# A change to a kernel

A Trainium2 kernel in raw Bass. Each change is traced through the code before it is run; then its result is given, and at the end why.

## The inputs

From the reference program:

~~~python
kernel_name = 'mk_adj_preln_d2_adj_256_64c5e9'
_drawn_inputs = setup_inputs
def setup_inputs(seed: int = 0):
    np.random.seed(seed)
    _w = jnp.asarray
    def _rec_inputs():
        import jax
        import jax.numpy as jnp
        _gk = jax.random.key(seed)
        x = -0.0002928 + 1 * jax.random.normal(jax.random.fold_in(_gk, 1), (8, 2048, 256), jnp.float32)
        _w = (1.0 + jnp.arange(2048, dtype=jnp.float32)) ** -0.5
        _w = _w / _w.mean()
        _pij = jnp.clip(0.00195312 * _w[:, None] * _w[None, :], 0.0, 1.0)
        _a = jax.random.uniform(jax.random.fold_in(_gk, 2), (8, 2048, 2048)) < _pij
        adj = _a.astype(jnp.int32)
        return x, adj
    x, adj = _rec_inputs()
    def _L0_gnn_setup():
        import jax, jax.numpy as jnp
        import numpy as np
        NEG_INF = -1000000000.0
        LEAKY_SLOPE = 0.2
        key = jax.random.key(seed)
        k1, k2, k3, k4, k5 = jax.random.split(key, 5)
        B, N, F_in, F_out = (8, 2048, 256, 256)
        x = jax.random.normal(k1, (B, N, F_in), dtype=jnp.float32)
        adj = jax.random.randint(k2, (B, N, N), 0, 2, dtype=jnp.int32)
        W = jax.random.normal(k3, (F_out, F_in), dtype=jnp.float32) * 0.05
        a_src = jax.random.normal(k4, (F_out,), dtype=jnp.float32) * 0.05
        a_dst = jax.random.normal(k5, (F_out,), dtype=jnp.float32) * 0.05
        return {'x': x, 'adj': adj, 'W': W, 'a_src': a_src, 'a_dst': a_dst}
    _L0_gnn_all = _L0_gnn_setup()
    _L0_gnn_in = {k: v for k, v in _L0_gnn_all.items() if k in ('W', 'a_src', 'a_dst', )}
    del _L0_gnn_all
    def _L1_gnn_setup():
        import jax, jax.numpy as jnp
        import numpy as np
        NEG_INF = -9000000000000000.0
        ALPHA = 0.2
        key = jax.random.key(seed)
        k1, k2, k3, k4 = jax.random.split(key, 4)
        B, N, C_IN, C_OUT, H = (8, 2048, 256, 256, 4)
        node_feats = jax.random.normal(k1, (B, N, C_IN), dtype=jnp.float32)
        adj_matrix = jax.random.randint(k2, (B, N, N), 0, 2, dtype=jnp.int32)
        eye = jnp.eye(N, dtype=jnp.int32)[None]
        adj_matrix = jnp.maximum(adj_matrix, eye)
        W = jax.random.normal(k3, (C_OUT, C_IN), dtype=jnp.float32) * (1.414 / np.sqrt(C_IN))
        b = jnp.zeros((C_OUT,), dtype=jnp.float32)
        a = jax.random.normal(k4, (H, 2 * (C_OUT // H)), dtype=jnp.float32) * 0.1
        return {'node_feats': node_feats, 'adj_matrix': adj_matrix, 'W': W, 'b': b, 'a': a}
    _L1_gnn_all = _L1_gnn_setup()
    _L1_gnn_in = {k: v for k, v in _L1_gnn_all.items() if k in ('W', 'b', 'a', )}
    del _L1_gnn_all
    return {
        "x": x,
        "adj": adj,
        "L0_gnn_W": _L0_gnn_in["W"],
        "L0_gnn_a_src": _L0_gnn_in["a_src"],
        "L0_gnn_a_dst": _L0_gnn_in["a_dst"],
        "L1_gnn_W": _L1_gnn_in["W"],
        "L1_gnn_b": _L1_gnn_in["b"],
        "L1_gnn_a": _L1_gnn_in["a"],
    }
def setup_inputs(seed=0):
    import zlib
    import numpy as np
    out = dict(_drawn_inputs(seed))
    spreads = {'L1_gnn_b': (0.0, 0.1)}
    factors = {}
    for name, (base, spread) in spreads.items():
        noise = np.random.default_rng([zlib.crc32(name.encode()), seed]).standard_normal(out[name].shape)
        drawn = base * np.exp(spread * noise) if base else spread * noise
        out[name] = jnp.asarray(drawn.astype(out[name].dtype))
    for name, factor in factors.items():
        out[name] = (out[name] * factor).astype(out[name].dtype)
    return out
~~~

## The kernel

This version passes the check below. Parts that the changes do not touch are left out, as marked.

~~~python
import concourse.bass as bass
from concourse import mybir
from contextlib import ExitStack
def gat_two_layers(nc: bass.Bass, x_in: bass.AP, adj: bass.AP, W0: bass.AP, a0_src: bass.AP, a0_dst: bass.AP,
                   W1: bass.AP, b1: bass.AP, a1: bass.AP, out: bass.AP):
    fp32, bf16, fp16 = mybir.dt.float32, mybir.dt.bfloat16, mybir.dt.float16
    u8, i8, u32, fp8 = mybir.dt.uint8, mybir.dt.int8, mybir.dt.uint32, mybir.dt.float8e4
    ALU, ACT, AX = mybir.AluOpType, mybir.ActivationFunctionType, mybir.AxisListType
    B, N, F = x_in.shape
    P = 128
    KC = F // P
    NJ = N // P
    CH = 4
    NC = NJ // CH
    CI = CH * P
    H = a1.shape[0]
    C = F // H
# ... lines 18 to 23 left out
    JG = 4
    G = NJ // JG
    HG = H * G
    BRING = 4
    CRING = 2
    CG = HG - G
    LEAD = 3
    CF = C + 1
    NS, NN = 3 * CF, 2 * CF
    ROWS = 2
    MARK = 64.0
    LOW = 2.0 ** 11
    LEAKY = 0.2
    EPS = 1e-5
    TINY = 1.2e-38
    CHUNKS = B * NC
    XSLOTS = 2 * NC
    MSLOTS = NC + 2
    def order(do_a, do_b, do_m, do_l):
        events = []
        for h in range(H):
            last = h == H - 1
            a = [("A", G * h + i) for i in range(G)] if do_a else [None] * G
            g = [("G", h, i) for i in range(G)] if do_b else [None] * G
            m = [("M", h, i) for i in range(2)] if do_m else [None] * 2
            load = [("L", 1 + (h + ROWS) // CH, (h + ROWS) % CH)] if (do_m if h + ROWS < CH else do_l) else []
# ... lines 50 to 63 stand in the diff
            if e[0] == "A":
                if nxt and nxt[0] == "G":
                    out_order += [("C0", nxt[2])] if nxt[1] == 0 else []
# ... lines 67 to 75 stand in the diff
    NR = CRING
    ctx = ExitStack()
    with ctx:
        def sb(name, shape, dt=fp32):
            return ctx.enter_context(nc.sbuf_tensor(name, shape, dt))
# ... lines 81 to 87 left out
        AT_NUMA = AT_C + CRING * JG * CI
        AT_NUMS = AT_NUMA + CH * (F + 1) * 4
# ... lines 90 to 97 left out
        numA = part(AT_NUMA, CH * (F + 1) * 4, fp32).rearrange("p (k e) -> p k e", k=CH)
        numS = part(AT_NUMS, CH * NS * 4, fp32).rearrange("p (k e) -> p k e", k=CH)
        numN = part(AT_NUMN, CH * NN * 4, fp32).rearrange("p (k e) -> p k e", k=CH)
        S1 = part(0, NJ * E1 * 4, fp32).rearrange("p (j e) -> p j e", j=NJ)
# ... lines 102 to 104 left out
        split = part(AT_NUMS, CH * H * CF * 4, fp32).rearrange("p (j e) -> p j e", e=CF)
# ... lines 106 to 108 left out
        xb = sb("xb", [P, XSLOTS, CH, F])
        S0 = sb("S0", [P, NJ, E0])
        Sw = sb("Sw", [P, NJ, H, 3, CF], bf16)
        Sv = sb("Sv", [P, NJ, H, 2, CF], fp16)
# ... lines 113 to 117 left out
        bias = sb("bias", [P, E1])
        ident = sb("ident", [P, P])
        identb = sb("identb", [P, P], bf16)
# ... lines 121 to 136 stand in the diff
        scale = sb("scale", [P, H])
        scale_inv = sb("scale_inv", [P, H])
        d_part = [sb("d_part0", [P, 1]), sb("d_part1", [P, H])]
# ... lines 140 to 148 left out
        alone = sb("alone", [P, NC, CH])
        denA = sb("denA", [P, CH])
        denB = sb("denB", [P, CH])
        accA = pb("accA", [P, CH, 512])
        accB = pb("accB", [P, 3, 512])
        misc_ps = pb("misc_ps", [P, 512])
# ... lines 155 to 166 stand in the diff
        def heads_view(L, col):
            if L == 0:
                return S0[:, :, F + col:F + col + 1]
            return S1.rearrange("p j (h e) -> p j h e", h=H)[:, :, :, C + col]
        def layer_index(ph, L):
            return 2 * ph if L == 0 else 2 * ph - 1
        def misc_before(kind, ph):
            first = 3 + NC
# ... lines 175 to 194 left out
        def wait(eng, s, value):
            if not isinstance(value, int) or value > 0:
                eng.wait_ge(s, value)
        def wait_alone(eng, s, value):
            wait(eng, s, value)
            eng.sem_inc(S["passed"], 1)
# ... lines 201 to 203 left out
                steps("A", STEP_A, 0, c)
# ... lines 205 to 207 left out
                    steps("AB", STEP_AB, ph, c)
            features("AB", B - 1)
            with eng.Fori(0, NC - 2) as c:
                steps("AB", STEP_AB, B - 1, c)
            steps("AB", STEP_AB_NEXT_LAST, B - 1, NC - 2)
            steps("AB", STEP_AB_LAST, B - 1, NC - 1)
            features("B", B)
            with eng.Fori(0, NC) as c:
                steps("B", STEP_B, B, c)
# ... lines 217 to 253 left out
        def _(pool):
            adj_view = adj.rearrange("b (q r p) n -> (b q) r p n", r=CH, p=P)
            def load_adj(q, r):
# ... lines 257 to 262 stand in the diff
                load_adj(0, r)
            pool.memset(half[:, :], 0.5)
            pool.memset(minus_half[:, :], -0.5)
            pool.memset(minus_one[:, :], -1.0)
# ... lines 267 to 274 left out
            last.then_inc(S["consts"], 1)
            pool.wait_ge(S["bound"], 1)
            pool.tensor_tensor(w_norm[:, :], w_norm[:, :], half[:, 0:KC], ALU.pow).then_inc(S["bound"], 1)
            pool.wait_ge(S["bound"], 4)
            pool.tensor_tensor(scale[:, :], scale_inv[:, :], minus_one[:, 0:H], ALU.pow).then_inc(S["bound"], 1)
            for r in range(ROWS, CH):
# ... lines 281 to 365 stand in the diff
                        xs = xb[:, (n + NC) % XSLOTS, :, h * C:(h + 1) * C]
                        ns, nn = numS[:, :, 0:CF], numN[:, :, 0:CF]
# ... lines 368 to 373 stand in the diff
                        done(0)
                        pool.tensor_tensor(nn, nn, low, ALU.add)
                        pool.tensor_tensor(ns, ns, numS[:, :, 2 * CF:3 * CF], ALU.add).then_inc(S["b_sum"], 1)
# ... lines 377 to 381 left out
                        pool.tensor_tensor(ns, ns, nn, ALU.add).then_inc(S["b_sum"], 1)
                        done(3)
                        pool.tensor_scalar(denB[:, :], ns[:, :, C], TINY, None, ALU.max).then_inc(S["b_sum"], 1)
# ... lines 385 to 392 left out
                        pool.tensor_tensor(xs, xs, ns[:, :, 0:C], ALU.add).then_inc(S["x2_ready"], 1)
# ... lines 394 to 397 left out
        def _(act):
            act.sem_inc(S["a_moved"], 1)
            act.sem_inc(S["b_moved"], 1)
# ... lines 401 to 427 left out
            def move_rb(misc, unit):
                act.wait_ge(S["misc_done"], misc + 1)
                nc.scalar.activation(Rb[:, unit, :], misc_ps[:, :], ACT.Copy).then_inc(S["misc_used"], 1)
            for r in range(CH):
                for half_ in range(2):
                    move_mask(0, r, half_)
# ... lines 434 to 444 stand in the diff
                    act.wait_ge(S["yt_turned"], f + 1)
                    wait(act, S["feat_done"], CH * (f - 1))
                    for k in range(KC):
                        nc.scalar.activation(yT[:, s, k, :], accA[:, k, :], ACT.Copy,
# ... lines 449 to 458 stand in the diff
                    nc.scalar.activation(v[L][:, :, :], dd[L][:, :, :], ACT.Exp, scale=LEAKY)\
                        .then_inc(S["exp_ready"], 1)
                    if L == 1:
                        nc.scalar.activation(wv[:, :, :], dd[1][:, :, :], ACT.Exp)
                    nc.scalar.activation(w[L][:, :, :], dd[L][:, :, :], ACT.Exp, scale=1 - LEAKY)
                    col = slice(H, H + 1) if L == 0 else slice(0, H)
                    nc.scalar.activation(R[:, :, col], ss[L][:, :, :], ACT.Exp, scale=-(1 - LEAKY))\
# ... lines 466 to 471 stand in the diff
                    norm(1, 0)
                    move_yt(1, 0)
                    wait(act, S["x1_ready"], NC * ph + 1)
                    norm(1, 1)
                    for t in range(1, NC):
# ... lines 477 to 479 left out
                        elif kind == "AB":
                            norm(0, 0)
                if kind == "A":
                    norm(0, 0)
                if kind == "B":
# ... lines 485 to 490 stand in the diff
                move_yt(0, 1)
                norm(0, 2)
# ... lines 493 to 496 left out
                norm(0, 3)
                move_features(1)
                if kind == "AB":
# ... lines 500 to 512 stand in the diff
                first_r = True
                def compare(i):
                    h, g, slot = i // G, i % G, i % CRING
                    if g == 0:
                        act.wait_ge(S["misc_used"], rb_for(kind, ph, c, h))
                    skipped = 0 if i - CRING >= G else G
                    act.wait_ge(S["n_ready"], HG * (n - NC) + (NR + i - CRING + 1 - skipped))
                    for jj in range(JG):
                        last = nc.scalar.activation(cmp[:, slot, jj, :], Rb[:, h, :], ACT.Sign,
                                                    bias=w[1][:, JG * g + jj, h:h + 1], scale=-1.0)
                    last.then_inc(S["c_ready"], 1)
                for e in events:
# ... lines 525 to 533 left out
                            act.wait_ge(S["tile_ready"], NJ * n + NJ)
# ... lines 535 to 540 left out
                    elif e[0] == "G":
                        i = G * e[1] + e[2] + LEAD
                        if G <= i < HG:
                            compare(i)
# ... lines 545 to 552 stand in the diff
                        h = e[1]
                        act.wait_ge(S["bits_free"], HG * (n - NC) + (BRING + G * h + G))
                        act.wait_ge(S["x2_ready"], H * (n - NC) + (h + 1))
# ... lines 556 to 562 left out
        def _(pe):
# ... lines 564 to 608 left out
            def features(kind, ph):
                def turn_y(L, t):
                    f, s = NC * layer_index(ph, L) + t, t % 2
                    wait(pe, S["yt_ready"], 2 * f)
                    for k in range(CH):
                        pe.wait_ge(S["y_ready"], CH * f + (k + 1))
# ... lines 615 to 617 left out
                    last.then_inc(S["yt_turned"], 1)
                def feats(L, t):
# ... lines 620 to 627 stand in the diff
                        last.then_inc(S["feat_done"], 1)
                def turn_max(L):
                    i, m = layer_index(ph, L), misc_before_layer(kind, ph, L)
                    pe.wait_ge(S["chain"], 4 * i + 1)
                    wait(pe, S["misc_used"], m)
                    wait(pe, S["mask_ready"], turned_before(kind, ph))
# ... lines 634 to 637 left out
                def mean(L):
# ... lines 639 to 673 left out
                if kind == "AB":
                    first_r(1, (2, 3))
                feats(0, 3)
# ... lines 677 to 683 stand in the diff
                turned = 2 * CH * CHUNKS if kind == "B" else 2 * CH * n + 2 * CH
                first_r = True
                for e in events:
                    if e[0] == "A":
# ... lines 688 to 693 stand in the diff
                                                    S0[:, j, 0:F + 1], start=j == 0, stop=j == NJ - 1)
# ... lines 695 to 704 stand in the diff
                            j = JG * g + jj
                            for k in range(CH):
# ... lines 707 to 729 left out
        def _(dve):
            dve.sem_inc(S["tile_free"], RING)
            dve.sem_inc(S["bits_free"], BRING)
            dve.sem_inc(S["n_ready"], NR)
            dve.wait_ge(S["w_loaded"], 16 * (6 + 2 * H))
            nc.vector.tensor_tensor(squares, Wn[:, 1, :, :], Wn[:, 1, :, :], ALU.mult).then_inc(S["setup"], 1)
# ... lines 736 to 738 left out
            nc.vector.tensor_reduce(w_norm[:, :], squares, AX.X, ALU.add).then_inc(S["bound"], 1)
            dve.wait_ge(S["bound"], 2)
            nc.vector.scalar_tensor_tensor(out=f_bound[:, :], in0=w_norm[:, :], scalar=float(F) ** 0.5,
                                           in1=b_abs[:, :], op0=ALU.mult, op1=ALU.add).then_inc(S["bound"], 1)
            dve.wait_ge(S["prep_t"], 4 * KC + 2)
            nc.vector.tensor_reduce(scale_inv[:, :], accA[:, 3, 0:F].rearrange("p (h c) -> p h c", h=H),
                                    AX.X, ALU.max).then_inc(S["setup"], 1)
# ... lines 746 to 777 stand in the diff
                    if L == 0 and kind == "AB":
                        dve.wait_ge(S["misc_done"], misc_before_layer(kind, ph, 1) + 2)
                    nc.vector.tensor_reduce(ysums[:, :], ysum[:, L, :, :], AX.X, ALU.add).then_inc(S["chain"], 1)
                def shifted(L):
# ... lines 782 to 788 left out
                    nc.vector.tensor_tensor(ss[L][:, :, :], heads_view(L, 1), dmax_b, ALU.add).then_inc(S["chain"], 1)
# ... lines 790 to 793 left out
                    if L == 0:
                        nc.vector.tensor_scalar(mean_h[0][:, :], misc_ps[:, 0:E0], 1.0 / N, None, ALU.mult)\
                            .then_inc(S["misc_used"], 1)
                    else:
                        nc.vector.memset(heads_view(1, 0), 1.0)
                        nc.vector.scalar_tensor_tensor(out=mean_h[1][:, :], in0=misc_ps[:, 0:E1], scalar=1.0 / N,
                                                       in1=bias[:, :], op0=ALU.mult, op1=ALU.add)\
# ... lines 801 to 807 stand in the diff
                        nc.vector.tensor_copy(S0[:, js, F:F + 1], v[0][:, js, :]).then_inc(S["hv_ready"], 1)
                def split_features(t):
                    js = slice(CH * t, CH * t + CH)
                    i = NC * (ph - 1) + t
                    raw = S1[:, js, :].rearrange("p j (h e) -> p (j h) e", h=H)[:, :, 0:CF]
                    parts = Sw[:, js, :, :, :].rearrange("p j h a e -> p (j h) a e")
                    if t == 0:
                        dve.wait_ge(S["misc_used"], misc_before_layer(kind, ph, 1) + 2)
                        dve.wait_ge(S["exp_ready"], 4 * ph)
                        dve.wait_ge(S["x2_ready"], H * NC * (ph - 1) + 1)
                    else:
                        dve.wait_ge(S["sw_ready"], i)
                    ws = wv[:, js, :].rearrange("p j h -> p (j h)").unsqueeze(2)
                    nc.vector.tensor_tensor(split, raw, ws.to_broadcast([P, CH * H, CF]), ALU.mult)\
                        .then_inc(S["s_made"], 1)
                    dve.wait_ge(S["s_made"], i + 1)
                    nc.vector.tensor_copy(parts[:, :, 0, :], split).then_inc(S["s_chain"], 1)
                    dve.wait_ge(S["s_chain"], 3 * i + 1)
                    nc.vector.tensor_tensor(split, split, parts[:, :, 0, :], ALU.subtract).then_inc(S["s_chain"], 1)
                    dve.wait_ge(S["s_chain"], 3 * i + 2)
                    nc.vector.tensor_copy(parts[:, :, 1, :], split).then_inc(S["s_chain"], 1)
# ... lines 829 to 863 stand in the diff
                for e in vector_order(events):
                    if e[0] == "A":
                        j = e[1]
                        if j == 0:
                            dve.wait_ge(S["misc_used"], rb_for(kind, ph, c, H if kind != "A" else 0))
                            dve.wait_ge(S["mask_ready"], 2 * CH * n + 2 * CH)
                        if j % 2 == 0:
                            dve.wait_ge(S["tile_free"], NJ * n + (j + 2))
# ... lines 872 to 877 stand in the diff
                            first_compare = False
                            dve.wait_ge(S["misc_used"], rb_for(kind, ph, c, 0))
                            dve.wait_ge(S["sv_ready"], NC * ph)
# ... lines 881 to 886 left out
                    slot = g % BRING
# ... lines 888 to 918 left out
~~~

## The check

Each version is built for the chip and then run in the instruction-level simulator with its race detector on. The run must end, and the outputs must be finite and agree with the reference within bounds. A version can fail by a data race, a semaphore race, a deadlock, NaN or inf, wrong values, a read of memory that it has not written, or a refusal by the build. The simulator fills memory that was never written with NaN and refuses most reads of bytes that still belong to an earlier tile. The race detector takes semaphore waits and drains, with what follows from them, as order. Queue order serves between TensorE's matmuls and transposes, except in the row-tile case below; on another engine it does not order a compute instruction's write after an earlier compute instruction's read, whatever the distance. It also counts as data races, when nothing orders them, two engines on one PSUM bank and 32-partition quadrant, reads included; two matmuls from different row tiles of one tiling mode into one bank and quadrant; and two Pool instructions in which different Q7 cores both read or both write the same 16 partitions, the cores being counted from each operand's start partition. A wait on an engine's compute instruction covers its earlier compute instructions. Most reads of SBUF or PSUM bytes last written under another tensor's name are refused, padding included.

## Change 1, to the kernel above

~~~diff
--- before.py
+++ after.py
@@ -50,14 +50,15 @@
             r = [("R", h)] if do_b else []
             ra = [("R", H)] if do_a and last else []
             ea = [("EA",)] if do_a and last else []
+            x1 = [("X1",)] if do_a and last else []
             eb = [("EB", h)] if do_b else []
             if not last:
                 events += [a[0], a[1], g[0], m[0], g[1], a[2], m[1]] + load + [g[2], a[3]] + r + [g[3]] + eb
             else:
-                events += [a[0], a[1], m[0], g[0], a[2], m[1]] + load + [g[1], a[3]] + ea + r + [g[2]] + ra + [g[3]] + eb
+                events += [a[0], a[1], m[0], g[0], a[2], m[1]] + load + [g[1], a[3]] + ea + r + [g[2]] + ra + [g[3]] + x1 + eb
         return [e for e in events if e]
     def vector_order(events):
-        work = [e for e in events if e[0] in "AG"]
+        work = [e for e in events if e[0] in ("A", "G", "X1")]
         out_order = []
         for i, e in enumerate(work):
             nxt = work[i + 1] if i + 1 < len(work) else None
@@ -67,9 +68,13 @@
                     out_order += [("N", nxt[1], nxt[2]), e, ("S", nxt[1], nxt[2])]
                 else:
                     out_order += [e]
+            elif e[0] == "X1":
+                out_order += [e]
             elif ("N", e[1], e[2]) not in out_order:
                 out_order += [("C0", e[2])] if e[1] == 0 else []
                 out_order += [("N", e[1], e[2]), ("S", e[1], e[2])]
+            if e[0] == "G" and e[1:] == (0, 0):
+                out_order += [("MEAN",)]
         return out_order
     STEP_A, STEP_AB, STEP_B = order(1, 0, 1, 1), order(1, 1, 1, 1), order(0, 1, 0, 0)
     STEP_AB_NEXT_LAST, STEP_AB_LAST = order(1, 1, 1, 0), order(1, 1, 0, 0)
@@ -121,16 +126,16 @@
         mean_h = [sb("mean_h0", [P, E0]), sb("mean_h1", [P, E1])]
         ysum = sb("ysum", [P, 2, KC, NC])
         ysums = sb("ysums", [P, KC])
-        stats = sb("stats", [P, 2, CH, 6])
-        mv = sb("mv", [P, 2, CH, 2])
-        var_eps = sb("var_eps", [P, 2, CH])
-        neg_mean = sb("neg_mean", [P, 2, CH])
+        stats = sb("stats", [P, 3, CH, 6])
+        mv = sb("mv", [P, 3, CH, 2])
+        var_eps = sb("var_eps", [P, 3, CH])
+        neg_mean = sb("neg_mean", [P, 3, CH])
         half = sb("half", [P, CH])
         minus_half = sb("minus_half", [P, CH])
         minus_one = sb("minus_one", [P, CH])
         alone_now = sb("alone_now", [P, CH])
-        rstd = sb("rstd", [P, 2, CH])
-        shift = sb("shift", [P, 2, CH])
+        rstd = sb("rstd", [P, 2, NC, CH])
+        shift = sb("shift", [P, 2, NC, CH])
         w_norm = sb("w_norm", [P, KC])
         b_abs = sb("b_abs", [P, KC])
         f_bound = sb("f_bound", [P, KC])
@@ -155,12 +160,13 @@
         turn_ps = misc_ps[:, :].bitcast(bf16).rearrange("p (j i) -> p j i", j=8)
         S_AT = ((0, 0), (0, NS), (1, 0), (2, 0))
         N_AT = ((1, NS), (1, NS + NN), (2, NS), (2, NS + NN))
-        names = """w_loaded consts prep_t prep_e bound x_loaded0 x_loaded1 x_loaded2 x_loaded3 adj0 adj1
-            stats_done mv_ready ve_ready rstd_ready norm_ready y_ready yt_turned yt_ready feat_done feat_moved
-            chain exp_ready scaled hv_ready s_made s_chain n_chain sw_ready sv_ready misc_done misc_used
-            tile_ready tile_free c_ready c0_ready n_ready bits_ready bits_free mask_turned mask_ready
-            a_moved a_den a_quot a_mean x1_ready mean_made mean_added b_moved b_sum b_den x2_ready
-            out_done r_now passed setup""".split()
+        names = """w_loaded consts prep_t prep_e bound setup x_loaded0 x_loaded1 x_loaded2 x_loaded3 adj0 adj1
+            stats_done0 stats_done1 mv_ready0 mv_ready1 ve_ready0 ve_ready1 rstd_ready0 rstd_ready1
+            norm_ready0 norm_ready1 y_ready yt_turned yt_ready feat_done feat_moved0 feat_moved1
+            chain exp_ready scaled hv_ready hv_late s_made s_chain n_made n_high n_rest sw_ready sv_ready
+            misc_done misc_used tile_ready tile_free c_ready c0_ready n_ready bits_ready bits_free
+            mask_turned mask_ready a_moved a_den a_rec a_sum x1_ready mean_added b_moved b_sum b_den x2_ready
+            out_done r_now passed""".split()
         S = {n: sem(n) for n in names}
         x_loaded = [S[f"x_loaded{t}"] for t in range(NC)]
         adj_loaded = [S[f"adj{r}"] for r in range(ROWS)]
@@ -257,6 +263,7 @@
                 wait(pool, S["mask_turned"], 2 * CH * q + 2 * (r - ROWS + 1))
                 pool.dma_start(adj_rows[:, r % ROWS, :], adj_view[q, r, :, :]).then_inc(adj_loaded[r % ROWS], 16)
             pool.sem_inc(S["x1_ready"], 1)
+            pool.sem_inc(S["norm_ready1"], 1)
             pool.sem_inc(S["x2_ready"], 1)
             pool.memset(a_cols[:, :, :], 0.0).then_inc(S["consts"], 1)
             for r in range(ROWS):
@@ -281,85 +288,57 @@
                 load_adj(0, r)
             for r in range(ROWS):
                 load_adj(1, r)
+            def norm(L, n, slot, place):
+                mv_ready, ve_ready = S[f"mv_ready{L}"], S[f"ve_ready{L}"]
+                rstd_ready, norm_ready = S[f"rstd_ready{L}"], S[f"norm_ready{L}"]
+                if L == 0:
+                    wait_alone(pool, norm_ready, n - 1)
+                wait_alone(pool, mv_ready, n + 1)
+                pool.tensor_scalar(var_eps[:, slot, :], mv[:, slot, :, 1], EPS, None, ALU.add)
+                pool.tensor_scalar(neg_mean[:, slot, :], mv[:, slot, :, 0], -1.0, None, ALU.mult)\
+                    .then_inc(ve_ready, 1)
+                pool.wait_ge(ve_ready, n + 1)
+                pool.tensor_tensor(rstd[:, L, place, :], var_eps[:, slot, :], minus_half[:, :], ALU.pow)\
+                    .then_inc(rstd_ready, 1)
+                pool.wait_ge(rstd_ready, n + 1)
+                pool.tensor_tensor(shift[:, L, place, :], rstd[:, L, place, :], neg_mean[:, slot, :], ALU.mult)\
+                    .then_inc(norm_ready, 1)
             def features(kind, ph):
-                for L in {"A": (0,), "AB": (1, 0), "B": (1,)}[kind]:
-                    first = NC * layer_index(ph, L)
+                if kind == "A":
                     for t in range(NC):
-                        f, s = first + t, t % 2
-                        pool.wait_ge(S["mv_ready"], f + 1)
-                        wait_alone(pool, S["y_ready"], CH * (f - 1))
-                        pool.tensor_scalar(var_eps[:, s, :], mv[:, s, :, 1], EPS, None, ALU.add)
-                        pool.tensor_scalar(neg_mean[:, s, :], mv[:, s, :, 0], -1.0, None, ALU.mult)\
-                            .then_inc(S["ve_ready"], 1)
-                        pool.wait_ge(S["ve_ready"], f + 1)
-                        pool.tensor_tensor(rstd[:, s, :], var_eps[:, s, :], minus_half[:, :], ALU.pow)\
-                            .then_inc(S["rstd_ready"], 1)
-                        pool.wait_ge(S["rstd_ready"], f + 1)
-                        pool.tensor_tensor(shift[:, s, :], rstd[:, s, :], neg_mean[:, s, :], ALU.mult)\
-                            .then_inc(S["norm_ready"], 1)
-                if kind == "A":
+                        norm(0, t, t % 2, t)
                     return
+                if kind == "AB":
+                    for t in range(NC - 1):
+                        norm(0, NC * ph + t, t % 2, t)
                 wait_alone(pool, S["exp_ready"], 4 * ph)
                 pool.tensor_tensor(v[1][:, :, :], v[1][:, :, :],
                                    scale[:, :].unsqueeze(1).to_broadcast([P, NJ, H]), ALU.mult)
                 pool.tensor_tensor(Rs[:, :, :], R[:, :, 0:H],
                                    scale_inv[:, :].unsqueeze(1).to_broadcast([P, NJ, H]), ALU.mult)\
                     .then_inc(S["scaled"], 1)
+                if kind == "AB":
+                    norm(0, NC * ph + (NC - 1), (NC - 1) % 2, NC - 1)
                 wait_alone(pool, S["scaled"], ph)
+                def raw_of(t):
+                    return S1[:, CH * t:CH * t + CH, :].rearrange("p j (h e) -> p (j h) e", h=H)[:, :, 0:CF]
+                def rest(t):
+                    high = Sv[:, CH * t:CH * t + CH, :, 0, :].rearrange("p j h e -> p (j h) e")
+                    wait_alone(pool, S["n_high"], NC * (ph - 1) + (t + 1))
+                    pool.tensor_tensor(raw_of(t), raw_of(t), high, ALU.subtract).then_inc(S["n_rest"], 1)
                 for t in range(NC):
-                    js = slice(CH * t, CH * t + CH)
-                    i = NC * (ph - 1) + t
-                    raw = S1[:, js, :].rearrange("p j (h e) -> p (j h) e", h=H)[:, :, 0:CF]
-                    parts = Sv[:, js, :, :, :].rearrange("p j h a e -> p (j h) a e")
-                    wait_alone(pool, S["s_made"], i + 1)
-                    vs = v[1][:, js, :].rearrange("p j h -> p (j h)").unsqueeze(2)
-                    pool.tensor_tensor(raw, raw, vs.to_broadcast([P, CH * H, CF]), ALU.mult)\
-                        .then_inc(S["n_chain"], 1)
-                    wait_alone(pool, S["n_chain"], 3 * i + 1)
-                    pool.tensor_copy(parts[:, :, 0, :], raw).then_inc(S["n_chain"], 1)
-                    wait_alone(pool, S["n_chain"], 3 * i + 2)
-                    pool.tensor_tensor(raw, raw, parts[:, :, 0, :], ALU.subtract).then_inc(S["n_chain"], 1)
-                    wait_alone(pool, S["n_chain"], 3 * i + 3)
-                    pool.tensor_scalar(parts[:, :, 1, :], raw, LOW, None, ALU.mult).then_inc(S["sv_ready"], 1)
+                    wait_alone(pool, S["s_made"], NC * (ph - 1) + (t + 1))
+                    vs = v[1][:, CH * t:CH * t + CH, :].rearrange("p j h -> p (j h)").unsqueeze(2)
+                    pool.tensor_tensor(raw_of(t), raw_of(t), vs.to_broadcast([P, CH * H, CF]), ALU.mult)\
+                        .then_inc(S["n_made"], 1)
+                    if t:
+                        rest(t - 1)
+                rest(NC - 1)
             def steps(kind, events, ph, c):
                 n = ph * NC + c
-                if kind != "A":
-                    x1 = xb[:, (n + NC) % XSLOTS, :, :].rearrange("p k (h c) -> p k h c", h=H)
-                    prod = numA[:, :, 0:F].rearrange("p k (h c) -> p k h c", h=H)
-                    mean = mean_h[1][:, :].rearrange("p (h e) -> p h e", h=H)[:, :, 0:C]
-                    wait_alone(pool, S["sw_ready"], NC * ph)
-                    for k in range(CH):
-                        last = pool.tensor_tensor(prod[:, k, :, :], mean,
-                                                  alone[:, c, k:k + 1].unsqueeze(2).to_broadcast([P, H, C]), ALU.mult)
-                    last.then_inc(S["mean_made"], 1)
-                    wait_alone(pool, S["mean_made"], n - (NC - 1))
-                    for k in range(CH):
-                        last = pool.tensor_tensor(x1[:, k, :, :], x1[:, k, :, :], prod[:, k, :, :], ALU.add)
-                    last.then_inc(S["mean_added"], 1)
-                    wait_alone(pool, S["mean_added"], n - (NC - 1))
                 for e in events:
-                    if e[0] == "EA":
-                        xs = xb[:, n % XSLOTS, :, :]
-                        wait_alone(pool, S["a_moved"], n + 2)
-                        pool.tensor_scalar(alone_now[:, :], numA[:, :, F], 0.0, None, ALU.is_equal)
-                        pool.tensor_scalar(denA[:, :], numA[:, :, F], TINY, None, ALU.max).then_inc(S["a_den"], 1)
-                        wait_alone(pool, S["a_den"], 2 * n + 1)
-                        pool.tensor_copy(alone[:, c, :], alone_now[:, :])
-                        pool.tensor_tensor(denA[:, :], denA[:, :], minus_one[:, :], ALU.pow)\
-                            .then_inc(S["a_den"], 1)
-                        pool.wait_ge(S["a_den"], 2 * n + 2)
-                        pool.tensor_tensor(numA[:, :, 0:F], numA[:, :, 0:F],
-                                           denA[:, :].unsqueeze(2).to_broadcast([P, CH, F]), ALU.mult)\
-                            .then_inc(S["a_quot"], 1)
-                        pool.wait_ge(S["a_quot"], n + 1)
-                        pool.tensor_tensor(xs, xs, numA[:, :, 0:F], ALU.add).then_inc(S["a_mean"], 1)
-                        wait_alone(pool, S["a_mean"], 2 * n + 1)
-                        for k in range(CH):
-                            last = pool.tensor_tensor(numA[:, k, 0:F], mean_h[0][:, 0:F],
-                                                      alone_now[:, k:k + 1].to_broadcast([P, F]), ALU.mult)
-                        last.then_inc(S["a_mean"], 1)
-                        wait_alone(pool, S["a_mean"], 2 * n + 2)
-                        pool.tensor_tensor(xs, xs, numA[:, :, 0:F], ALU.add).then_inc(S["x1_ready"], 1)
+                    if e[0] == "X1":
+                        norm(1, n, 2, c)
                     elif e[0] == "EB":
                         h = e[1]
                         g = H * (n - NC) + h
@@ -368,6 +347,8 @@
                         def done(i):
                             wait_alone(pool, S["b_sum"], 6 * g + (i + 1))
                         wait_alone(pool, S["b_moved"], g + 2)
+                        if h == 0:
+                            wait_alone(pool, S["mean_added"], n - (NC - 1))
                         low = numN[:, :, CF:2 * CF]
                         pool.tensor_scalar(low, low, 1 / LOW, None, ALU.mult)
                         pool.tensor_tensor(ns, ns, numS[:, :, CF:2 * CF], ALU.add).then_inc(S["b_sum"], 1)
@@ -434,11 +415,11 @@
             def features(kind, ph):
                 def norm(L, t):
                     f, s = NC * layer_index(ph, L) + t, t % 2
-                    act.wait_ge(S["norm_ready"], f + 1)
+                    act.wait_ge(S[f"norm_ready{L}"], NC * (ph - L) + (t + 1 + L))
                     wait(act, S["yt_turned"], f - 1)
                     for k in range(CH):
                         nc.scalar.activation(y[:, s, k, :], xb[:, (NC * (ph - L) + t) % XSLOTS, k, :], ACT.Relu,
-                                             bias=shift[:, s, k:k + 1], scale=rstd[:, s, k:k + 1])\
+                                             bias=shift[:, L, t, k:k + 1], scale=rstd[:, L, t, k:k + 1])\
                             .then_inc(S["y_ready"], 1)
                 def move_yt(L, t):
                     f, s = NC * layer_index(ph, L) + t, t % 2
@@ -449,10 +430,9 @@
                                              accum_out=ysum[:, L, k, t:t + 1]).then_inc(S["yt_ready"], 1)
                 def move_features(t):
                     for k in range(CH):
-                        g = CH * (NC * layer_index(ph, 0) + t) + k
-                        act.wait_ge(S["feat_done"], g + 1)
+                        act.wait_ge(S["feat_done"], CH * (NC * layer_index(ph, 0) + t) + (k + 1))
                         nc.scalar.activation(S0[:, CH * t + k, :], accA[:, 2 + k % 2, 0:E0], ACT.Copy)\
-                            .then_inc(S["feat_moved"], 1)
+                            .then_inc(S["feat_moved0"], 1)
                 def exps(L):
                     i = layer_index(ph, L)
                     act.wait_ge(S["chain"], 4 * i + 4)
@@ -466,6 +446,16 @@
                         .then_inc(S["exp_ready"], 1)
                     act.wait_ge(S["exp_ready"], 2 * i + 2)
                     nc.scalar.activation(R_now[:, :, col], R[:, 0:CH, col], ACT.Copy).then_inc(S["r_now"], 1)
+                def high(t):
+                    act.wait_ge(S["n_made"], NC * (ph - 1) + (t + 1))
+                    nc.scalar.activation(Sv[:, CH * t:CH * t + CH, :, 0, :].rearrange("p j h e -> p (j h) e"),
+                                         S1[:, CH * t:CH * t + CH, :].rearrange("p j (h e) -> p (j h) e", h=H)[:, :, 0:CF],
+                                         ACT.Copy).then_inc(S["n_high"], 1)
+                def low(t):
+                    act.wait_ge(S["n_rest"], NC * (ph - 1) + (t + 1))
+                    nc.scalar.activation(Sv[:, CH * t:CH * t + CH, :, 1, :].rearrange("p j h e -> p (j h) e"),
+                                         S1[:, CH * t:CH * t + CH, :].rearrange("p j (h e) -> p (j h) e", h=H)[:, :, 0:CF],
+                                         ACT.Copy, scale=LOW).then_inc(S["sv_ready"], 1)
                 m1, m0 = misc_before_layer(kind, ph, 1) + 2, misc_before_layer(kind, ph, 0) + 2
                 if kind != "A":
                     wait(act, S["n_ready"], NR + HG * (NC * ph - NC))
@@ -485,6 +475,11 @@
                     exps(1)
                     for unit in range(H):
                         move_rb(m1 + unit, unit)
+                    high(0)
+                    for t in range(1, NC):
+                        high(t)
+                        low(t - 1)
+                    low(NC - 1)
                     return
                 move_yt(0, 0)
                 norm(0, 1)
@@ -500,13 +495,29 @@
                     move_rb(m1, 0)
                     move_rb(m1 + 1, 1)
                 move_yt(0, 3)
+                if kind == "AB":
+                    high(0)
                 move_features(2)
                 if kind == "AB":
                     move_rb(m1 + 2, 2)
                     move_rb(m1 + 3, 3)
+                    high(1)
                 move_features(3)
+                if kind == "AB":
+                    low(0)
                 exps(0)
                 move_rb(m0, H)
+                for t in range(NC // 2, NC):
+                    for j in range(CH * t, CH * t + CH):
+                        nc.scalar.activation(S0[:, j, 0:F], S0[:, j, 0:F], ACT.Copy, scale=v[0][:, j, :])
+                    js = slice(CH * t, CH * t + CH)
+                    nc.scalar.activation(S0[:, js, F:F + 1], v[0][:, js, :], ACT.Copy).then_inc(S["hv_late"], 1)
+                if kind == "AB":
+                    high(2)
+                    low(1)
+                    high(3)
+                    low(2)
+                    low(3)
             def steps(kind, events, ph, c):
                 n = ph * NC + c
                 misc = misc_before_step(kind, ph, c)
@@ -545,8 +556,6 @@
                     elif e[0] == "EA":
                         act.wait_ge(S["tile_free"], NJ * n + (RING + NJ))
                         act.wait_ge(S["x1_ready"], n + 1)
-                        if kind != "A":
-                            act.wait_ge(S["mean_added"], n - (NC - 1))
                         nc.scalar.activation(numA[:, :, :], accA[:, :, 0:F + 1], ACT.Copy)\
                             .then_inc(S["a_moved"], 1)
                     elif e[0] == "EB":
@@ -620,8 +629,10 @@
                     f, s = NC * layer_index(ph, L) + t, t % 2
                     pe.wait_ge(S["yt_ready"], 2 * f + 2)
                     for k in range(CH):
-                        g = CH * f + k
-                        wait(pe, S["feat_moved"], g - 1)
+                        if L == 0 and kind == "AB" and CH * t + k < 2:
+                            pe.wait_ge(S["feat_moved1"], CH * NC * ph + (k - 1))
+                        elif CH * t + k >= 2:
+                            pe.wait_ge(S[f"feat_moved{L}"], CH * NC * (ph - L) + (CH * t + k - 1))
                         for kc in range(KC):
                             last = nc.tensor.matmul(accA[:, 2 + k % 2, 0:COLS[L]], yT[:, s, kc, k * P:(k + 1) * P],
                                                     WT[L][:, kc, :], start=kc == 0, stop=kc == KC - 1)
@@ -677,7 +688,6 @@
                 turn_max(0)
                 mean(0)
                 first_r(0, (H,))
-                wait_alone(pe, S["hv_ready"], NC * ph + NC)
             def steps(kind, events, ph, c):
                 n = ph * NC + c
                 misc = misc_before_step(kind, ph, c)
@@ -688,6 +698,11 @@
                         j = e[1]
                         if j == 0:
                             pe.wait_ge(S["a_moved"], n + 1)
+                        if j % CH == 0:
+                            t = j // CH
+                            early = t < NC // 2
+                            wait_alone(pe, S["hv_ready" if early else "hv_late"],
+                                       NC // 2 * ph + (t + 1 - (0 if early else NC // 2)))
                         pe.wait_ge(S["tile_ready"], NJ * n + (j + 1))
                         for k in range(CH):
                             last = nc.tensor.matmul(accA[:, k, 0:F + 1], tiles[:, j % RING, k * P:(k + 1) * P],
@@ -695,10 +710,10 @@
                         last.then_inc(S["tile_free"], 1)
                     elif e[0] == "G":
                         h, g = e[1:]
+                        if h == 0:
+                            wait_alone(pe, S["sw_ready"], NC * (ph - 1) + (g + 1))
+                            wait_alone(pe, S["sv_ready"], NC * (ph - 1) + (g + 1))
                         if g == 0:
-                            if h == 0:
-                                pe.wait_ge(S["sw_ready"], NC * ph)
-                                pe.wait_ge(S["sv_ready"], NC * ph)
                             pe.wait_ge(S["b_moved"], H * (n - NC) + (h + 1))
                         wait_alone(pe, S["bits_ready"], HG * (n - NC) + (G * h + g + 1))
                         for jj in range(JG):
@@ -746,32 +761,28 @@
             dve.wait_ge(S["setup"], 3)
             nc.vector.tensor_scalar(scale_inv[:, :], scale_inv[:, :], 1.0, 2.0 ** -14, ALU.max, ALU.mult)\
                 .then_inc(S["bound"], 1)
+            def mean_variance(L, n, slot, used):
+                wait_alone(dve, S[f"norm_ready{L}"], used)
+                for k in range(CH):
+                    last = nc.vector.bn_stats(stats[:, slot, k, :], xb[:, n % XSLOTS, k, :])
+                last.then_inc(S[f"stats_done{L}"], 1)
+                wait_alone(dve, S[f"stats_done{L}"], n + 1)
+                for k in range(CH):
+                    last = nc.vector.bn_aggr(mv[:, slot, k, :], stats[:, slot, k, :])
+                last.then_inc(S[f"mv_ready{L}"], 1)
             def features(kind, ph):
-                def statistics(L, t):
-                    f, s = NC * layer_index(ph, L) + t, t % 2
-                    b = ph - L
-                    xs = xb[:, (NC * b + t) % XSLOTS, :, :]
-                    if L == 0:
-                        dve.wait_ge(x_loaded[t], 16 * b + 16)
-                    else:
-                        dve.wait_ge(S["x1_ready"], NC * b + (t + 2))
-                    wait_alone(dve, S["norm_ready"], f - 1)
-                    for k in range(CH):
-                        last = nc.vector.bn_stats(stats[:, s, k, :], xs[:, k, :])
-                    last.then_inc(S["stats_done"], 1)
-                    wait_alone(dve, S["stats_done"], f + 1)
-                    for k in range(CH):
-                        last = nc.vector.bn_aggr(mv[:, s, k, :], stats[:, s, k, :])
-                    last.then_inc(S["mv_ready"], 1)
+                def statistics0(t):
+                    dve.wait_ge(x_loaded[t], 16 * ph + 16)
+                    mean_variance(0, NC * ph + t, t % 2, NC * ph + t - 1)
                 def move_features(t):
                     for k in range(CH):
                         g = CH * (NC * layer_index(ph, 1) + t) + k
                         dve.wait_ge(S["feat_done"], g + 1)
                         nc.vector.tensor_tensor(S1[:, CH * t + k, :], accA[:, 2 + k % 2, 0:E1], bias[:, :], ALU.add)\
-                            .then_inc(S["feat_moved"], 1)
+                            .then_inc(S["feat_moved1"], 1)
                 def maxima(L):
                     first = NC * layer_index(ph, L)
-                    dve.wait_ge(S["feat_moved"], CH * (first + NC))
+                    dve.wait_ge(S[f"feat_moved{L}"], CH * NC * (ph - L + 1))
                     nc.vector.tensor_reduce(d_part[L][:, :], heads_view(L, 0).rearrange("p j h -> p h j"),
                                             AX.X, ALU.max).then_inc(S["chain"], 1)
                     dve.wait_ge(S["yt_ready"], 2 * (first + NC))
@@ -801,7 +812,7 @@
                             .then_inc(S["misc_used"], 1)
                 def scale_features():
                     dve.wait_ge(S["exp_ready"], 4 * ph + 1)
-                    for t in range(NC):
+                    for t in range(NC // 2):
                         for j in range(CH * t, CH * t + CH):
                             nc.vector.tensor_scalar(S0[:, j, 0:F], S0[:, j, 0:F], v[0][:, j, :], None, ALU.mult)
                         js = slice(CH * t, CH * t + CH)
@@ -829,35 +840,35 @@
                     dve.wait_ge(S["s_chain"], 3 * i + 3)
                     nc.vector.tensor_tensor(parts[:, :, 2, :], split, parts[:, :, 1, :], ALU.subtract)\
                         .then_inc(S["sw_ready"], 1)
-                if kind != "A":
+                both = kind == "AB"
+                if kind == "A":
                     for t in range(NC):
-                        statistics(1, t)
+                        statistics0(t)
+                else:
+                    if both:
+                        statistics0(0)
+                        statistics0(1)
                     move_features(0)
-                    if kind == "AB":
-                        statistics(0, 0)
                     move_features(1)
-                    if kind == "AB":
-                        statistics(0, 1)
+                    if both:
+                        statistics0(2)
                     move_features(2)
                     move_features(3)
                     maxima(1)
-                    if kind == "AB":
-                        statistics(0, 2)
                     shifted(1)
-                    if kind == "AB":
-                        statistics(0, 3)
-                    for t in range(NC if kind == "B" else 2):
-                        split_features(t)
-                else:
-                    for t in range(NC):
-                        statistics(0, t)
+                    split_features(0)
+                    if both:
+                        statistics0(3)
+                    split_features(1)
+                    split_features(2)
+                    if not both:
+                        split_features(3)
                 if kind != "B":
                     maxima(0)
                     shifted(0)
                     scale_features()
-                if kind == "AB":
-                    for t in range(2, NC):
-                        split_features(t)
+                if both:
+                    split_features(3)
             def steps(kind, events, ph, c):
                 n = ph * NC + c
                 first_compare = True
@@ -872,6 +883,40 @@
                         nc.vector.scalar_tensor_tensor(out=tiles[:, j % RING, :], in0=Rb[:, H, :],
                                                        scalar=w[0][:, j, :], in1=mask[:, n % MSLOTS, j, :],
                                                        op0=ALU.max, op1=ALU.mult).then_inc(S["tile_ready"], 1)
+                        continue
+                    if e[0] == "MEAN":
+                        for k in range(CH):
+                            xk = xb[:, (n + NC) % XSLOTS, k, :].rearrange("p (h c) -> p h c", h=H)
+                            last = nc.vector.scalar_tensor_tensor(
+                                out=xk, in0=mean_h[1][:, :].rearrange("p (h e) -> p h e", h=H)[:, :, 0:C],
+                                scalar=alone[:, c, k:k + 1], in1=xk, op0=ALU.mult, op1=ALU.add)
+                        last.then_inc(S["mean_added"], 1)
+                        continue
+                    if e[0] == "X1":
+                        if kind != "A":
+                            dve.wait_ge(S["mean_added"], n - (NC - 1))
+                        dve.wait_ge(S["a_moved"], n + 2)
+                        nc.vector.tensor_scalar(alone_now[:, :], numA[:, :, F], 0.0, None, ALU.is_equal)
+                        nc.vector.tensor_scalar(alone[:, c, :], numA[:, :, F], 0.0, None, ALU.is_equal)
+                        nc.vector.tensor_scalar(denA[:, :], numA[:, :, F], TINY, None, ALU.max)\
+                            .then_inc(S["a_den"], 1)
+                        dve.wait_ge(S["a_den"], n + 1)
+                        nc.vector.reciprocal(denA[:, :], denA[:, :]).then_inc(S["a_rec"], 1)
+                        xs = xb[:, n % XSLOTS, :, :]
+                        for k in range(CH):
+                            last = nc.vector.scalar_tensor_tensor(
+                                out=xs[:, k, :], in0=mean_h[0][:, 0:F], scalar=alone_now[:, k:k + 1],
+                                in1=xs[:, k, :], op0=ALU.mult, op1=ALU.add)
+                        last.then_inc(S["a_sum"], 1)
+                        dve.wait_ge(S["a_rec"], n + 1)
+                        dve.wait_ge(S["a_sum"], n + 1)
+                        for k in range(CH):
+                            last = nc.vector.scalar_tensor_tensor(
+                                out=xs[:, k, :], in0=numA[:, k, 0:F], scalar=denA[:, k:k + 1],
+                                in1=xs[:, k, :], op0=ALU.mult, op1=ALU.add)
+                        last.then_inc(S["x1_ready"], 1)
+                        dve.wait_ge(S["x1_ready"], n + 2)
+                        mean_variance(1, n, 2, n + 1)
                         continue
                     if e[0] == "C0":
                         if first_compare:
~~~

### Trace

1. Hunks in order.
 - `order`, `vector_order`: new events X1 (end of last head, before EB) and MEAN (after G(0,0)).
 - Buffers: `stats/mv/var_eps/neg_mean` gain slot 2; `rstd/shift` become [P,2,NC,CH]. Semaphores are split per layer.
 - Pool: `norm` helper, EA removed, `rest`, extra `mean_added` wait in EB; one initial increment of `norm_ready1`.
 - Act: new `norm` counts, `high`/`low` write Sv, half of the S0 scaling; one EA wait removed.
 - PE: new `feat_moved0/1`, `hv_ready/hv_late` and per-g `sw_ready/sv_ready` waits.
 - DVE: `mean_variance`, reordered features, MEAN and X1.

2. Event lists. In a last head the DVE work is A…, G(3,3), X1. An A followed by X1 falls into `else: [e]`. MEAN follows N/S of G(0,0), once per step, and only where G exists. The string test `e[0] in "AG"` becomes a tuple, so "X1" is matched properly. EA was already a tag that PE and DVE ignored, so another unknown tag falls through the printed chains.

3. Layer-1 counters. Does `mean_variance(1, n, 2, n + 1)` pass at n=0? Pool's `sem_inc(S["norm_ready1"], 1)` gives 1, and the wait wants 1. Norm n leaves n+2, so trip n+1 wants n+2 and gets it. Act wants `NC*(ph-1)+t+2`, which is norm index NC(ph-1)+t. Pool's slot-2 scratch has no own wait for L=1, but `mv_ready1` n+1 follows DVE's wait on norm n-1, which orders the overwrite.

4. Layer-0 counters. Slot t%2, wait n-1, meaning norm n-2 finished: 0 or less skips at n=0,1, then 1, 2. Pool waits the same. Place t of `rstd` is reread by Act only in features; the next phase's write follows `mv_ready0`, which follows DVE's X1 wait on `a_moved`, which Act issues after those reads.

5. X1 on DVE. `a_moved` starts at 1, EA(n) makes n+2, and X1 waits n+2. `denA`, `alone_now` and `alone` are covered by `a_den` n+1; the reciprocal by `a_rec`; the first xs pass by `a_sum`; bn_stats by `x1_ready` n+2. EA(n+1) waits `x1_ready` n+2 before rewriting numA. The largest reciprocal is 1/1.2e-38, about 8.3e37, finite, and multiplies zero numerators.

6. `x1_ready` now has two incrementers, Pool's initial 1 and DVE. Can DVE's first increment meet EA(0)'s wait for 1? X1(0) waits for `a_moved` 2, which EA(0) gives, so only Pool's increment can release EA(0), and DVE's comes after it.

7. MEAN. It updates `xb[(n+NC)%8]`, which X1 wrote one phase before and which DVE already waited on. Act's norm(1,t) reads precede through y_ready, PE and feat_done. `mean_h[1]` is settled by `misc_used` in split_features(0). X1 overwrites `alone[:, c]` only after `mean_added` n-3. Pool's EB h=0 waits the same count. The operand `scalar=alone[:, c, k:k+1]` puts a loop register into a pointer scalar's address. The printed old code used such an offset only in a broadcast tensor operand; the Trainium skill does not say whether the builder takes it as a scalar.

8. Lost order through Pool. `norm_ready` formerly came after Pool's last EB; now norm_ready1 precedes it, so Act's norm(1,0) may overlap Pool reading numS/numN. Does y share those bytes? The layout of y is left out. `split` starts at AT_NUMS and holds 4*4*65*4 = 4160 bytes, and it is live in AB while y and yT hold layer 0, so y cannot lie there. Act keeps explicit waits `n_ready` before norm(1,0) and `x1_ready` NC*ph+1 before norm(1,1), which fits y meeting cmp and numA. The printed lines show no collision.

9. Features liveness, AB. DVE does statistics0(0),(1), the layer-1 moves, shifted(1), split(0), then statistics0(3). Pool's norm(0,3) follows `exp_ready` 4ph. Act's norm(0,3) is printed after the left-out lines 493–496; since move_rb(m1,0) follows it and needs layer-1 exps, exps(1) must stand in those lines, ahead of norm(0,3). So nothing circles there.

10. Sv pipeline, tile by tile. Pool does mult0, mult1, rest0, mult2, rest1, mult3, rest2, rest3. Act does high0, high1, low0, exps(0), late scaling, high2, low1, high3, low2, low3. rest0 needs high0; low0 needs rest0, after mult1; low1 needs rest1, after mult2; high3 needs mult3, after DVE's split(3), which follows scale_features and thus exps(0). Every arrow points backward in each list. In B the order is high0, high1, low0, high2, low1, high3, low2, low3, also feasible.

11. Sv and S1 hazards. Previous PE reads of Sv end before `x2_ready` in split(0), and `n_made` follows `s_made`. `rest` waits n_high, `low` waits n_rest, and sv_ready of low(t) covers high(t). PE's group g reads j=4g..4g+3, which is tile t=g, after count NC(ph-1)+g+1. S1's bytes are reused by compares only after DVE's retained `sv_ready` NC*ph in C0.

12. Act scaling of S0. Same-engine reads need a wait: move_features is covered by `chain` 4i+4, since maxima waited all of `feat_moved0`; `v[0]` by the `exp_ready` 2i+2 wait inside exps. A [P,1] scale pointer is allowed on ScalarE. The F column's readers in maxima and shifted precede `chain`. PE waits hv_ready 2ph+1, 2ph+2, then hv_late 2ph+1, 2ph+2: two increments per phase each.

13. accA banks 2,3. Layer 1 indices 0,1 have no feat_moved wait, yet yt_ready follows Act after EA's read. Layer 0 in AB wants feat_moved1 16ph-1 and 16ph, exactly the last two layer-1 moves. Later indices want i-1 of their own layer. PE's first A matmuls wait hv_ready, which follows exps(0) and so all moves.

14. X1 liveness. EA needs only tiles and earlier compares; DVE issues S(3,3) before X1, and Pool's X1 precedes EB(3), which nothing in X1 needs. Act's EB(3) wants x2 of head 2, issued earlier.

15. Space grows by under 1 KiB per partition; the total cannot be formed.

16. Weighing: no fault follows from the printed lines. The riskiest new access is Act's early y write beside Pool's EB, answered by the live range of `split`; next is the register-addressed scalar of MEAN, a possible build refusal. The forecast is that the version passes.

Verdict before the run: it passes the check (chance of passing: 69 in 100).

### Result

The version passed the check.

## Why change 1 passed

A near version failed with a semaphore race:

~~~text
SemaphoreRace: Activation (I-2209) increments semaphore 126:feat_moved from 32 to 33 and is not ordered after DVE (I-9242)'s wait for it >= 32, which can be met by DVE (I-9236) (incremented it to 32) and also by this update: on hardware the wait may pass after either.
~~~

From that version to this one:

~~~diff
--- before.py
+++ after.py
@@ -163,5 +163,5 @@
         names = """w_loaded consts prep_t prep_e bound setup x_loaded0 x_loaded1 x_loaded2 x_loaded3 adj0 adj1
             stats_done0 stats_done1 mv_ready0 mv_ready1 ve_ready0 ve_ready1 rstd_ready0 rstd_ready1
-            norm_ready0 norm_ready1 y_ready yt_turned yt_ready feat_done feat_moved
+            norm_ready0 norm_ready1 y_ready yt_turned yt_ready feat_done feat_moved0 feat_moved1
             chain exp_ready scaled hv_ready hv_late s_made s_chain n_made n_high n_rest sw_ready sv_ready
             misc_done misc_used tile_ready tile_free c_ready c0_ready n_ready bits_ready bits_free
@@ -431,8 +431,7 @@
                 def move_features(t):
                     for k in range(CH):
-                        g = CH * (NC * layer_index(ph, 0) + t) + k
-                        act.wait_ge(S["feat_done"], g + 1)
+                        act.wait_ge(S["feat_done"], CH * (NC * layer_index(ph, 0) + t) + (k + 1))
                         nc.scalar.activation(S0[:, CH * t + k, :], accA[:, 2 + k % 2, 0:E0], ACT.Copy)\
-                            .then_inc(S["feat_moved"], 1)
+                            .then_inc(S["feat_moved0"], 1)
                 def exps(L):
                     i = layer_index(ph, L)
@@ -631,6 +630,8 @@
                     pe.wait_ge(S["yt_ready"], 2 * f + 2)
                     for k in range(CH):
-                        g = CH * f + k
-                        wait(pe, S["feat_moved"], g - 1)
+                        if L == 0 and kind == "AB" and CH * t + k < 2:
+                            pe.wait_ge(S["feat_moved1"], CH * NC * ph + (k - 1))
+                        elif CH * t + k >= 2:
+                            pe.wait_ge(S[f"feat_moved{L}"], CH * NC * (ph - L) + (CH * t + k - 1))
                         for kc in range(KC):
                             last = nc.tensor.matmul(accA[:, 2 + k % 2, 0:COLS[L]], yT[:, s, kc, k * P:(k + 1) * P],
@@ -779,8 +780,8 @@
                         dve.wait_ge(S["feat_done"], g + 1)
                         nc.vector.tensor_tensor(S1[:, CH * t + k, :], accA[:, 2 + k % 2, 0:E1], bias[:, :], ALU.add)\
-                            .then_inc(S["feat_moved"], 1)
+                            .then_inc(S["feat_moved1"], 1)
                 def maxima(L):
                     first = NC * layer_index(ph, L)
-                    dve.wait_ge(S["feat_moved"], CH * (first + NC))
+                    dve.wait_ge(S[f"feat_moved{L}"], CH * NC * (ph - L + 1))
                     nc.vector.tensor_reduce(d_part[L][:, :], heads_view(L, 0).rearrange("p j h -> p h j"),
                                             AX.X, ALU.max).then_inc(S["chain"], 1)
~~~

The riskiest point is the count that tells DVE its layer-1 moves are done. In AB, DVE moves layer 1 into S1 while Act moves layer 0 into S0.

The near version counted both in one `feat_moved`. At ph = 1, `maxima(1)` waits for `CH * (first + NC)` = 4 * (4 + 4) = 32, likely the wait of I-9242. DVE's last move makes 32, and Act's first layer-0 move makes 33. Under the message's rule this is a semaphore race: either update can meet the wait, and Act's is ordered neither after the wait nor after DVE's increment to 32. PE's first layer-0 matmul needed only 31 there, so Act's update could land before DVE's last move (not run).

In the kernel before the change, `maxima(1)` came before `statistics(0, 2)`. Act's `norm(0, 2)` needed those statistics, and likely preceded Act's first layer-0 move, whose call is left out. The change issues `statistics0(2)` before `move_features(2)`, which removes that order.

Here only DVE increments `feat_moved1` and only Act `feat_moved0`. `dve.wait_ge(S[f"feat_moved{L}"], CH * NC * (ph - L + 1))` asks for 16 at ph = 1, L = 1, which DVE alone supplies. PE keeps its order across layers with `CH * NC * ph + (k - 1)`, that is 15 and 16.

On a chip. No chip run of this version is shown, and a pass in the simulator leaves that open.

The trace in hindsight. The forecast was right. Step 13 came nearest: its counts 16ph-1 and 16ph are correct, but it never asked who may increment each semaphore, the question the near version fails; step 6 asked that only of `x1_ready`.

Step 7 is false in "only in a broadcast tensor operand": the old `pool.tensor_copy(alone[:, c, :], alone_now[:, :])` used the loop register in a plain output. Step 14 is false in "EA needs only tiles and earlier compares": EA also waits for `x1_ready` n + 1, from the previous X1, as step 5 says.

The pass settles for the checker the scalar operand of MEAN (step 7), the y layout (step 8) and the place of `exps(1)` (step 9). Steps 8 and 9 rested on left-out lines.

To carry over. When a change reorders work so that two engines' increments of one shared semaphore can overlap, check for each wait whether another engine's later increment is ordered after it or after the increments that it counts. If the removed order was the only protection, restore such an order, or give the counts one semaphore per incrementing engine, with every waiting threshold recounted.
